# A change to a kernel

A Trainium2 kernel in raw Bass. Each change is traced through the code before it is run; then its result is given, and at the end why.

## The inputs

From the reference program:

~~~python
kernel_name = 'mk_hybrid_d1_jaxref_r4_53d7ef'
~~~

The reference program's inputs, by name, type and shape:

~~~text
L0_attn_a_X: float32 [2, 2048, 256]
L0_attn_a_ln1_w: float32 [2, 256]
L0_attn_a_ln1_b: float32 [2, 256]
L0_attn_a_ln2_w: float32 [2, 256]
L0_attn_a_ln2_b: float32 [2, 256]
L0_attn_a_WQ: float32 [2, 8, 256, 32]
L0_attn_a_WK: float32 [2, 8, 256, 32]
L0_attn_a_WV: float32 [2, 8, 256, 32]
L0_attn_a_gn_w: float32 [2, 256]
L0_attn_a_gn_b: float32 [2, 256]
L0_attn_a_WG: float32 [2, 256, 256]
L0_attn_a_WO: float32 [2, 256, 256]
L0_attn_a_ffn_w1: float32 [2, 256, 1024]
L0_attn_a_ffn_b1: float32 [2, 1024]
L0_attn_a_ffn_w2: float32 [2, 1024, 256]
L0_attn_a_ffn_b2: float32 [2, 256]
L0_attn_b_Wq: float32 [256, 256]
L0_attn_b_Wk: float32 [64, 256]
L0_attn_b_Wv: float32 [64, 256]
L0_attn_b_Wo: float32 [256, 256]
L0_attn_b_q_gain: float32 [16]
L0_attn_b_pair_mix: float32 [8, 2, 2]
L0_ffn_w_up: float32 [1024, 256]
L0_ffn_w_down: float32 [256, 1024]
~~~

## The kernel

This version passes the check below. Parts that the changes do not touch are left out, as marked.

~~~python
from contextlib import ExitStack
import numpy as np
import concourse.bass as bass
from concourse import mybir
F32 = mybir.dt.float32
F32R = mybir.dt.float32r
BF16 = mybir.dt.bfloat16
ALU = mybir.AluOpType
ACT = mybir.ActivationFunctionType
AX = mybir.AxisListType
P = 128
D = 256
KD = D // P
FF = 1024
MF = FF // P
B, S = 2, 2048
L = 2
T = B * S
NT = T // P
TB = 4
NB = NT // TB
BT = TB * P
EPS = 1e-5
# ... lines 24 to 29 left out
def skewed(eng, body, n, first=1, last=1):
# ... lines 31 to 41 left out
def high_half(nc, job):
    src, hi, _ = job
# ... lines 44 to 47 left out
def at_third(idx):
    return isinstance(idx, int) and idx == 3
def last_block(b):
    return isinstance(b, int) and b == NB
def final_block(b):
    return isinstance(b, int) and b == NB - 1
def after_last(b):
# ... lines 55 to 63 stand in the diff
        def sb(n, shape, dt=F32):
            return c.enter_context(nc.sbuf_tensor(f"{name}_{n}", shape, dt))
        own_sems = []
# ... lines 67 to 74 stand in the diff
        xn, xt, xt_hi, xt_lo, mv, scale = lane
        h = sb("h", [P, R, BT])
        h_hi = sb("h_hi", [P, R, BT], F32R)
        h_lo = sb("h_lo", [P, R, BT], F32R)
        if ternary:
            table_set = sb("table_set", [P, 1])
            h_sq = sb("h_sq", [P, MF + 2, BT])
            sq_sums = sb("sq_sums", [P, P])
            ones = sb("ones", [P, SEG])
# ... lines 84 to 93 stand in the diff
            h_dump = sb("abs_weights", [P, 2 * BT])
            below = sb("below", [P, BT])
# ... lines 96 to 98 left out
            all_ones = sb("all_ones", [P, P])
        if window is not None:
# ... lines 101 to 108 stand in the diff
        v_cleared = sem("v_cleared")
        v_summed, v_centred = sem("v_summed"), sem("v_centred")
# ... lines 111 to 123 left out
        added = sem("added")
# ... lines 125 to 140 left out
        y_full = sem("y_full")
        y_done = sem("y_done")
        in_loaded = [sem(f"in_loaded{k}") for k in range(2)]
# ... lines 144 to 149 stand in the diff
        TOTAL = NB + (next_norm is not None)
        MEASURED = TOTAL + (next_norm == "ternary")
        KNOWN = 2 if ready else 0
        BEGUN = 2 if begun else 1
        at_first, at_second = (3, 5) if ternary else (1, 4)
# ... lines 155 to 184 left out
        def to_do(b):
            return live(b, NB) and not done(b)
# ... lines 187 to 189 left out
        def _(sp):
# ... lines 191 to 227 left out
            if loads:
                sp.wait_ge(prefetched, 16 * len(loads))
        @block.gpsimd
        def _(pool):
            if retired:
                nc.clear_and_free_semaphores(retired)
# ... lines 234 to 237 left out
            pool.wait_ge(powers_set, 4 if ternary else 3)
            if make_ternary:
                nc.gpsimd.memset(all_ones[:, :], 1.0).then_inc(ones_set, 1)
            if ready:
                pool.sem_inc(work_done, KNOWN * (5 if ternary else 1))
# ... lines 243 to 252 left out
            def window_gain():
                gain = window["gain"]
                pool.wait_ge(prefetched, 16 * len(loads))
                nc.gpsimd.memset(gain[:, WH:WH + WKV], 1.0)
                apart(pool, pool_waited)
                nc.gpsimd.tensor_scalar(gain[:, 0:WH], gain[:, 0:WH], WD ** -0.5, None, ALU.mult).then_inc(gain_set, 1)
            def first_head_scales():
# ... lines 260 to 265 left out
                nc.gpsimd.tensor_tensor(rms[:, 2, :], rms[:, 1, :], window["gain"][:, :], ALU.mult).then_inc(head_scaled, 1)
# ... lines 267 to 280 left out
            def scales(b, k):
# ... lines 282 to 288 left out
                nc.gpsimd.tensor_scalar(work[:, 0, :], mv[:, k, :, 1], EPS, None, ALU.add).then_inc(work_done, 1)
# ... lines 290 to 292 left out
            def squared_scales(b, k):
# ... lines 294 to 297 left out
                nc.gpsimd.tensor_scalar(work[:, 0, :], var, EPS, None, ALU.add).then_inc(work_done, 1)
# ... lines 299 to 311 left out
            def plain_scale(b, k):
# ... lines 313 to 315 left out
                nc.gpsimd.tensor_scalar(work[:, 0, :], mv[:, k, :, 1], EPS, None, ALU.add).then_inc(work_done, 1)
# ... lines 317 to 333 left out
            def add_squares(b, m, par):
# ... lines 335 to 338 left out
                nc.gpsimd.tensor_tensor(both, both, h_sq[:, m + 1, :], ALU.add).then_inc(sq_added, 1)
            def rows_rms(b):
# ... lines 341 to 345 left out
                nc.gpsimd.tensor_scalar(rms[:, 1, :], rms[:, 0, :], 1e-8, None, ALU.add).then_inc(rms_work, 1)
# ... lines 347 to 352 stand in the diff
                    for t in range(TB):
                        last = nc.gpsimd.tensor_tensor(blk[:, t, :], blk[:, t, :], x_in[:, k % 2, t, :], ALU.add)
# ... lines 355 to 357 left out
                for t in range(TB):
                    last = nc.gpsimd.tensor_tensor(blk[:, t, :], blk[:, t, :], out_bias[:, :], ALU.add)
                last.then_inc(added, 1)
# ... lines 361 to 399 left out
        def _(dve):
# ... lines 401 to 442 left out
            def residual(b, k):
# ... lines 444 to 446 left out
                dve.wait_ge(inv_done if ternary else added, b + 1)
                for s in range(2):
                    dve.wait_ge(y_full, 2 * b + s + 1)
                    if not ternary:
                        two = rows(b, 2 * s, 2)
                        nc.vector.tensor_tensor(two, yp[k][s][:, :].rearrange("p (t d) -> p t d", t=2), two, ALU.add
                                                ).then_inc(y_done, 1)
                        continue
                    for t in (2 * s, 2 * s + 1):
                        one = rows(b, t).rearrange("p o d -> p (o d)")
# ... lines 457 to 462 stand in the diff
                nc.vector.tensor_reduce(v_sums[:, :, :], vw, axis=AX.X, op=ALU.add).then_inc(v_summed, 1)
                dve.wait_ge(v_summed, 1)
                for j in range(KD):
                    last = nc.vector.scalar_tensor_tensor(
                        out=vw[:, j, :, :], in0=v_sums[:, j, :].unsqueeze(2).to_broadcast([P, H, HD]),
                        scalar=-1.0 / HD, in1=vw[:, j, :, :], op0=ALU.mult, op1=ALU.add)
# ... lines 469 to 487 left out
            def mix_weights(step):
                wo, mix, out_hi, out_lo = window["wo"], window["mix"], window["out_hi"], window["out_lo"]
                for a in range(2):
                    if step == 0:
                        if a == 0:
                            dve.wait_ge(prefetched, 16 * len(loads))
                        nc.vector.tensor_scalar(mixed[:, 0, a, :], wo[:, 0, :], mix[:, 0, a:a + 1], None, ALU.mult
                                                ).then_inc(mix_first, 1)
                    if step == 1:
                        dve.wait_ge(mix_first, a + 1)
                        nc.vector.scalar_tensor_tensor(out=mixed[:, 1, a, :], in0=wo[:, 1, :],
                                                       scalar=mix[:, 1, a:a + 1], in1=mixed[:, 0, a, :],
                                                       op0=ALU.mult, op1=ALU.add).then_inc(mix_whole, 1)
# ... lines 501 to 507 left out
            def first_square_sums():
                dve.wait_ge(v_cleared, 1)
                dve.wait_ge(sq_done, 1)
                nc.vector.tensor_reduce(window["sq_sum"][:, :], window["sq"][:, :, :],
                                        axis=AX.X, op=ALU.add).then_inc(sq_sum_done, 1)
# ... lines 513 to 528 left out
            def first_pad():
                heads, rot = WH + WKV, window["rot"]
                dve.wait_ge(rot_done, 1)
                nc.vector.tensor_tensor(rot[:, 0, :, :], rot[:, 0, :, :], rot[:, 1, :, :], ALU.add).then_inc(rot_sum_done, 1)
# ... lines 533 to 564 left out
                    nc.vector.tensor_copy(window["masks"][:, v_, :, cols].rearrange("p h (u m) -> p h u m", u=PAIRS),
                                          window["win_masks"][:, 2 if c_ else v_, :, :].unsqueeze(2).to_broadcast(
                                              [P, 2, PAIRS, P]))
                if g == 3 and window is not None and m == 5:
                    nc.vector.tensor_copy(window["ident_b"][:, :, :], window["win_masks"][:, 3, :, :])
                if g == 3 and window is not None and m == 6:
                    nc.vector.tensor_copy(window["ident_r"][:, :], ident[:, :])
            def body(i):
                for k in range(2):
                    g = 2 * i + k
                    b = g - 2
                    for m in range(MF):
# ... lines 577 to 590 left out
                        if 1 <= m < 3 and unmeasured(g):
                            statistics(g, 2 * m - 2)
# ... lines 593 to 599 stand in the diff
                        if isinstance(g, int):
                            for_next_stage(step_of(g), m)
            if ready:
                dve.sem_inc(xt_ready, KD * BEGUN)
                dve.sem_inc(stats_done, KNOWN * TB)
                dve.sem_inc(mv_done, KNOWN)
                dve.sem_inc(xn_done, BEGUN)
# ... lines 607 to 612 stand in the diff
            def hidden(b, m):
                act.wait_ge(h_full, MF * b + m + 1)
                at_least(act, h_ready, MF * b + m - R + 1)
                if m == R - 1:
                    at_least(act, y_full, 2 * b)
# ... lines 618 to 624 left out
                nc.scalar.activation(h_hi[:, m % R, :], hp[m % 2][:, :], fn, bias=bias).then_inc(h_read, 1)
# ... lines 626 to 632 left out
            def inputs(b, j, k):
                act.wait_ge(tp_full, KD * b + j + 1)
                at_least(act, h_full, MF * (b - 1))
                if ternary:
                    nc.scalar.activation(xt_hi[:, k, j, :], tp[j][:, :], ACT.Copy).then_inc(xt_read, 1)
# ... lines 638 to 647 left out
            def sums_out(b):
                act.wait_ge(sums_full, b + 1)
                at_least(act, ms_full, b)
                nc.scalar.activation(sq_sums[:, :], sqp[:, 0:P], ACT.Copy, scale=1.0 / FF).then_inc(sums_moved, 1)
            def first_raw(n):
# ... lines 653 to 657 left out
                nc.scalar.activation(window["raw"][:, n, :], tp[0][:, 0:(WH + 2 * WKV) * WD], ACT.Copy).then_inc(raw_done, 1)
            def for_next_stage(g, m):
# ... lines 660 to 664 left out
                if g == 3 and m == 0 and halves:
                    act.wait_ge(prefetched, 16 * len(loads))
# ... lines 667 to 670 left out
                if g == 2 and m >= 4 and make_ternary:
                    if m == 4:
                        act.wait_ge(prefetched, 16 * len(loads))
                    else:
                        act.wait_ge(w_summed, m - 4)
                    j, half = m // 2 - 2, m % 2
# ... lines 677 to 704 left out
        def _(pe):
            up_passes = [(xt_hi, w) for w in up] + [(xt_lo, up[0])]
            down_passes = [(h_hi, w) for w in down] + [(h_lo, down[0])]
            def up_product(b, m, k):
# ... lines 709 to 712 left out
                for n, (j, x, w) in enumerate(todo):
                    last = nc.tensor.matmul(hp[m % 2][:, :], w[:, j, m * P:(m + 1) * P], x[:, k, j, :],
                                            start=(n == 0), stop=(n == len(todo) - 1))
                last.then_inc(h_full, 1)
            def down_product(b, m, k, between=None):
# ... lines 718 to 723 stand in the diff
                    for n, (x, w) in enumerate(down_passes):
                        last_pass = n == len(down_passes) - 1
                        last = nc.tensor.matmul(yp[k][t // 2][:, (t % 2) * D:(t % 2 + 1) * D],
# ... lines 727 to 729 left out
                    if m == MF - 1 and t % 2 == 1:
                        last.then_inc(y_full, 1)
# ... lines 732 to 774 left out
            def transpose_sums(b):
                pe.wait_ge(sums_moved, b + 1)
                nc.tensor.transpose(sqp[:, 0:P], sq_sums[:, :], ident[:, :]).then_inc(ms_full, 1)
            def first_project(n):
# ... lines 779 to 781 left out
                qkv = window["qkv"]
# ... lines 783 to 793 left out
            def made_before():
                if ready:
                    pe.sem_inc(tp_full, KD * BEGUN)
                if begun:
                    pe.sem_inc(h_full, MF)
                    pe.sem_inc(h_used, MF - 1)
                    pe.sem_inc(y_full, 2)
# ... lines 801 to 832 left out
H, HD = 8, 32
HG = 4
NG = H // HG
CPB = S // BT
def retention_tables():
    half = HD // 2
# ... lines 839 to 842 left out
    up = vec[None, :] ** power
# ... lines 844 to 848 left out
    rotary = np.stack([cos, sin], 1).reshape(S // P, P, 2, 2, HD).transpose(1, 0, 2, 3, 4)
    gamma = 1.0 - np.exp(np.linspace(np.log(1.0 / 32), np.log(1.0 / 128), H))
    p = np.arange(P, dtype=np.float64)[:, None]
    decay = np.repeat(gamma, HD)[None, :] ** -p
    group_eps = EPS * gamma[None, :] ** (-2.0 * p)
    row = np.arange(P)
    carry = np.stack([dup(vec)[row % HD] * gamma[HG * j + row // HD] ** P for j in range(NG)], 1)
    own = row[:, None] // HD == row[None, :] // HD
    state = carry[:, :, None] * own[:, None, :]
    causal = (row[None, :] >= row[:, None]).astype(np.float64)
# ... lines 859 to 865 stand in the diff
            return c.enter_context(nc.sbuf_tensor(f"{name}_{n}", shape, dt))
        own_sems = []
        def sem(n):
            own_sems.append(nc.alloc_semaphore(f"{name}_{n}"))
            return own_sems[-1]
# ... lines 871 to 877 left out
        minus_half = sb("minus_half", [P, 2 * H])
# ... lines 879 to 887 left out
        gt = sb("gate", [P, 2, KD, BT])
# ... lines 889 to 892 left out
        rstd = sb("rstd", [P, 2 * H])
# ... lines 894 to 902 stand in the diff
        hp = (pj[0], tr[0])
        next_y = (sc[:, 3, :], sc[:, 1, :])
        next_tp = (sc[:, 0, :], sc[:, 2, :])
        next_scaled, next_xn_done, next_tp_full = sem("next_scaled"), sem("next_xn_done"), sem("next_tp_full")
        next_xt_read, h_full, h_read = sem("next_xt_read"), sem("h_full"), sem("h_read")
        h_ready, h_used, next_y_full = sem("h_ready"), sem("h_used"), sem("next_y_full")
# ... lines 909 to 913 left out
        x_loaded = [sem(f"x_loaded{k}") for k in range(NB)] if first is not None else []
# ... lines 915 to 920 stand in the diff
        mv_done = sem("mv_done")
# ... lines 922 to 942 left out
        y_full = sem("y_full")
# ... lines 944 to 960 left out
        NH = NT // 2
        AHEAD = 2 * TB
        HALVES = {(1, 5): 0, (1, 6): 1, (1, 7): 2, (N, 1): 3, (N, 2): 4, (N, 3): 5, (N, 5): 6, (N, 6): 7}
        block = c.enter_context(nc.Block(no_gpsimd_drain=True))
# ... lines 965 to 967 left out
        def rows(i, at, t, n=1):
# ... lines 969 to 974 left out
        def _(sp):
            if first is not None:
                for t in range(TB):
                    sp.dma_start(X[:, t, :], first["x"][P * t:P * (t + 1), :]).then_inc(tile_loaded[t], 16)
# ... lines 979 to 991 left out
            sp.wait_ge(prefetched, 16 * len(loads))
        @block.gpsimd
        def _(pool):
            if retired:
                nc.clear_and_free_semaphores(retired)
            nc.gpsimd.memset(minus_half[:, :], -0.5).then_inc(consts_set, 1)
# ... lines 998 to 1005 left out
            def scales(b, at):
# ... lines 1007 to 1012 left out
                nc.gpsimd.tensor_scalar(work[:, 0, kinds - 1, :], var, EPS, None, ALU.add).then_inc(eps_added, 1)
# ... lines 1014 to 1029 left out
            def first_scale(b):
                pool.wait_ge(mv_done, b + 1)
                apart(pool, pool_waited)
                nc.gpsimd.tensor_scalar(work[:, 0, 0, :], mv[:, b, :, 1], 1.0 if first is None else 1.0 + EPS,
                                        EPS if first is None else EPS * EPS, ALU.mult, ALU.add).then_inc(eps_added, 1)
# ... lines 1035 to 1037 left out
            def scale_in_place(b):
                apart(pool, pool_waited)
                nc.gpsimd.tensor_scalar(work[:, 0, 1, :], mv[:, b, :, 1], EPS, None, ALU.add).then_inc(eps_added, 1)
# ... lines 1041 to 1050 left out
            def second_scale():
# ... lines 1052 to 1055 left out
                nc.gpsimd.tensor_scalar(work[:, 0, 0, :], mv[:, 1, :, 1], EPS, None, ALU.add).then_inc(eps_added, 1)
# ... lines 1057 to 1059 left out
            def rotary_sum(n, at):
                pool.wait_ge(qk_read, n + 1)
                r, whole_ = at % 2, qk[:, at % TB, :, :, :]
                nc.gpsimd.tensor_tensor(whole_, whole_, qk_sin[:, r, :, :, :], ALU.add).then_inc(qk_done, 1)
            def group_rstd(q, at):
                pool.wait_ge(var_done, q + 1)
                at_least(pool, yn_done, q)
                nc.gpsimd.tensor_tensor(rstd[:, :], sums[:, 1, :], minus_half[:, :], ALU.pow).then_inc(rstd_done, 1)
# ... lines 1068 to 1071 left out
            def gated(q, at):
                pool.wait_ge(yt_read, q + 1)
                half = at % 2
# ... lines 1075 to 1101 left out
        def _(dve):
            def centre_values():
                vw = first["values"].rearrange("p k (h d) -> p k h d", h=H)
                dve.wait_ge(qkv_loaded, 16)
                nc.vector.tensor_reduce(v_sums[:, :, :], vw, axis=AX.X, op=ALU.add).then_inc(v_summed, 1)
# ... lines 1107 to 1157 left out
            def masked(n, at):
# ... lines 1159 to 1161 left out
                else:
                    dve.wait_ge(y_full, n)
# ... lines 1164 to 1168 left out
            def values(n, at):
                dve.wait_ge(v_full, n + 1)
                at_least(dve, y_full, n - 1)
                nc.vector.tensor_tensor(v[:, at % 2, :, :].rearrange("p h d -> p (h d)"), vp, decay[:, :], ALU.mult
                                        ).then_inc(v_done, 1)
            def next_state(n, at):
# ... lines 1175 to 1177 left out
                nc.vector.tensor_tensor(state_in[:, :, :], kv[:, 0:NG * HD].rearrange("p (j e) -> p j e", j=NG),
                                        own_state[:, par, :, :], ALU.add).then_inc(in_done, 1)
# ... lines 1180 to 1186 left out
            def square_sums(q):
                dve.wait_ge(sq_done, q + 1)
                at_least(dve, rstd_done, q)
                nc.vector.tensor_reduce(sums[:, 0, :], y_sq[:, :, :].rearrange("p t (h d) -> p (t h) d", h=H),
                                        axis=AX.X, op=ALU.add).then_inc(sq_sum_done, 1)
# ... lines 1192 to 1226 left out
            def hidden_low(m):
                dve.wait_ge(h_read, m + 1)
# ... lines 1229 to 1239 stand in the diff
                square_sums(NH - 2)
                gated_low(NH - 3)
# ... lines 1242 to 1253 left out
                residual(NH - 1, i, NH - 1 - 4 * i)
                next_input_low(0)
# ... lines 1256 to 1262 stand in the diff
                    return
                if fresh(b) or (after_last(b) and i == N):
# ... lines 1265 to 1269 left out
            def body(i):
# ... lines 1271 to 1273 left out
                for k in range(U):
# ... lines 1275 to 1321 left out
                    if isinstance(i, int) and (i, k) in HALVES:
                        dve.wait_ge(hi_done, HALVES[i, k] + 1)
                        low_half(nc, halves[HALVES[i, k]])
            if first is None:
# ... lines 1326 to 1331 stand in the diff
            def normalise(b, i, at):
                act.wait_ge(scale_done, b + 1)
# ... lines 1334 to 1362 left out
            def gates(b, m, at):
                act.wait_ge(g_full, KD * b + m + 1)
                at_least(act, gy_done, 2 * (b - 1))
                nc.scalar.activation(gt[:, at % 2, m, :], pj[1][:, :], ACT.Silu).then_inc(g_done, 1)
            def columns_out(n, at):
                act.wait_ge(y_full, n + 1)
# ... lines 1369 to 1392 left out
            def hidden(m):
# ... lines 1394 to 1398 left out
                nc.scalar.activation(h_hi[:, m % R, :], hp[m % 2][:, :], ACT.Silu, bias=bias).then_inc(h_read, 1)
# ... lines 1400 to 1430 left out
            def next_high(i, k):
                if isinstance(i, int) and (i, k) in HALVES:
                    act.wait_ge(prefetched, 16 * len(loads))
                    high_half(nc, halves[HALVES[i, k]]).then_inc(hi_done, 1)
            def body(i):
# ... lines 1436 to 1438 left out
                for k in range(U):
# ... lines 1440 to 1446 left out
                    if t % 2 == 0:
                        half = (k - AHEAD - 4) // 2
# ... lines 1449 to 1455 left out
                        half = (k - AHEAD - 6) // 2
# ... lines 1457 to 1466 left out
                    else:
# ... lines 1468 to 1479 left out
                        half = (k - AHEAD - 5) // 2
# ... lines 1481 to 1504 left out
        def _(pe):
# ... lines 1506 to 1516 left out
            def project_heads(n, b, at):
# ... lines 1518 to 1523 left out
                three(pj[0][:, :], tokens(at), lambda a, j: qkv[a][:, j, 0:2 * D], KD if halved else None
                      ).then_inc(qk_full, 1)
# ... lines 1526 to 1531 stand in the diff
            def gate_product(b, m, g, at):
# ... lines 1533 to 1551 left out
            def transpose_heads(n, at):
                pe.wait_ge(qk_done, n + 1)
                at_least(pe, tq_done, n)
                for f in range(2):
                    for j in range(NG):
                        col = (f * NG + j) * P
                        last = nc.tensor.transpose(
                            tr[0][:, col:col + P],
# ... lines 1560 to 1565 stand in the diff
                at_least(pe, y_moved, n - 1)
                at_least(pe, in_done, n - 1)
                at_least(pe, y_done, n - 1)
                for j in range(NG):
                    for h in range(HG):
                        strip = slice(HD * h, HD * (h + 1))
                        last = nc.tensor.matmul(sc[:, h, j * P:(j + 1) * P], qkt[strip, at % 2, 1, j, :],
                                                qkt[strip, at % 2, 0, j, :], start=True, stop=True)
                last.then_inc(sc_full, 1)
            def chunk_out(n, at):
# ... lines 1576 to 1598 left out
                last.then_inc(y_full, 1)
# ... lines 1600 to 1644 left out
            def down_product(m):
                pe.wait_ge(h_ready, m + 1)
                passes = [(h_hi, next_down[0]), (h_hi, next_down[1]), (h_lo, next_down[0])]
                for t in range(TB):
# ... lines 1649 to 1653 left out
                    if m == MF - 1 and t % 2 == 1:
                        last.then_inc(next_y_full, 1)
# ... lines 1656 to 1693 left out
            def body(i):
# ... lines 1695 to 1697 left out
                for k in range(U):
# ... lines 1699 to 1717 left out
                    else:
                        half = (k - AHEAD - 7) // 2
                        if live(4 * i + half, NH):
                            out_product(4 * i + half)
                        half = (k - AHEAD - 5) // 2
# ... lines 1723 to 1732 left out
WH, WKV, WD = 16, 4, 16
# ... lines 1734 to 1738 left out
def window_tables():
    half = WD // 2
# ... lines 1741 to 1747 left out
    own, before = np.where(m <= n, 0.0, MASKED), np.where(m > n, 0.0, MASKED)
    none = np.full((P, WIN), MASKED)
    kinds = [np.concatenate(x, 1) for x in ((own, none), (own, before), (before, own))]
    kinds.append(np.tile(np.eye(WIN), (2, 2)))
# ... lines 1752 to 1758 stand in the diff
        def sb(n, shape, dt=F32):
            return c.enter_context(nc.sbuf_tensor(f"{name}_{n}", shape, dt))
        own_sems = []
        def sem(n):
            own_sems.append(nc.alloc_semaphore(f"{name}_{n}"))
            return own_sems[-1]
        NH = WH + WKV
# ... lines 1766 to 1771 left out
        next_xn, _, lane_hi, lane_lo, next_mv, next_scale = lane
# ... lines 1773 to 1780 left out
        y_cols = sb("y_cols", [P, NC * PAIRS, P])
        inv = sb("inv", [P, 2, NC * PAIRS * WKV])
# ... lines 1783 to 1793 stand in the diff
            sem(f"next_{n}") for n in ("stats_done", "mv_done", "work_done", "scale_done", "xn_done", "tp_full", "hi_done"))
        stats_done = sem("stats_done")
# ... lines 1796 to 1824 left out
        y_full = sem("y_full")
# ... lines 1826 to 1838 left out
        block = c.enter_context(nc.Block(no_gpsimd_drain=True))
# ... lines 1840 to 1863 left out
        def _(pool):
            if retired:
                nc.clear_and_free_semaphores(retired)
# ... lines 1867 to 1876 left out
            def next_scales():
# ... lines 1878 to 1880 left out
                nc.gpsimd.tensor_scalar(next_work[:, 0, :], var, EPS, None, ALU.add).then_inc(next_work_done, 1)
# ... lines 1882 to 1895 left out
            def norm_scale(n, k):
# ... lines 1897 to 1899 left out
                nc.gpsimd.tensor_scalar(work[:, :], mv[:, k % 2, 1:2], EPS, None, ALU.add).then_inc(eps_added, 1)
# ... lines 1901 to 1903 left out
            def values(n, k):
                r = k % R
                pool.wait_ge(raw_done, n + 1)
                at_least(pool, y_full, n - 1)
                v_cols = raw[:, k % 2, NH * WD:QKV].rearrange("p (g d) -> p g d", g=WKV)
                apart(pool, pool_waited)
                nc.gpsimd.tensor_copy(v_odd[:, r, :, 0:WD], v_cols).then_inc(v_work, 1)
                pool.wait_ge(v_work, 2 * n + 1)
                apart(pool, pool_waited)
                nc.gpsimd.tensor_copy(v_even[0:WIN, r, :, 0:WD], v_cols[0:WIN]).then_inc(v_work, 1)
                pool.wait_ge(v_work, 2 * n + 2)
                apart(pool, pool_waited)
                nc.gpsimd.tensor_copy(v_even[WIN:P, (r + 2) % R, :, 0:WD], v_cols[WIN:P]).then_inc(v_done, 1)
                pool.wait_ge(v_done, n + 1)
            def head_scales(n):
# ... lines 1919 to 1923 left out
                nc.gpsimd.tensor_tensor(rms[:, 2, :], rms[:, 1, :], gain[:, :], ALU.mult).then_inc(rms_done, 1)
# ... lines 1925 to 1950 left out
        def _(dve):
# ... lines 1952 to 1955 left out
            for ready in (rot_done, rot_sum_done):
                dve.sem_inc(ready, 1)
            for ready in (stats_done, mv_done, xn_done):
                dve.sem_inc(ready, TB)
# ... lines 1960 to 2126 left out
        def _(act):
# ... lines 2128 to 2225 left out
        def _(pe):
# ... lines 2227 to 2263 left out
            def transpose_keys(n, k):
# ... lines 2265 to 2267 left out
                nc.tensor.transpose(tr[:, D:D + P], padded[:, k % 2, 2 * PAIRS, :, :].rearrange("p g d -> p (g d)"),
                                    ident[:, :]).then_inc(tk_full, 1)
# ... lines 2270 to 2316 left out
            def weighted(n, k):
# ... lines 2318 to 2330 left out
                last.then_inc(y_full, 1)
# ... lines 2332 to 2345 left out
            def out_product(n):
# ... lines 2347 to 2352 left out
                three(pj[:, 0:D], lambda a, j: ys[a][:, j, :, :].rearrange("p c n -> p (c n)"),
                      lambda b, j: out_w[b][:, j, :]).then_inc(wo_full, 1)
# ... lines 2355 to 2413 left out
def hybrid_block(nc, d, out):
    x_blocks = d["x"].rearrange("(b q) d -> b q d", q=BT)
    out_blocks = out.rearrange("(b q) d -> b q d", q=BT)
    with nc.cleanup_on_exit(), ExitStack() as ctx:
        def sb(n, shape, dt=F32, at=ctx):
            return at.enter_context(nc.sbuf_tensor(n, shape, dt))
        def pair(n, shape, at):
# ... lines 2421 to 2426 stand in the diff
        ident = kept["ident"]
        xn = sb("xn", [P, TB, D])
        xt = sb("xt", [P, KD, BT])
        xt_hi = sb("xt_hi", [P, 2, KD, BT], F32R)
        xt_lo = sb("xt_lo", [P, 2, KD, BT], F32R)
        lane = (xn, xt, xt_hi, xt_lo, sb("mean_var", [P, 2, TB, 2]), sb("scale", [P, 2, TB]))
        up_t = sb("up_ternary", [P, KD, FF], F32R)
        down_t = sb("down_ternary", [P, MF, D], F32R)
# ... lines 2435 to 2446 left out
        win_stage, at = {}, 0
# ... lines 2448 to 2457 left out
        with ExitStack() as c:
            tabs = {n: sb(n, list(d[n].shape), at=c)
                    for n in ("rotary", "decay", "group_eps", "carry", "state_decay", "causal")}
            qkv = pair("qkv", [P, KD, 3 * D], c)
            gate = pair("gate", [P, KD, D], c)
            out_w = pair("out_w", [P, KD, D], c)
            up = pair("up", [P, KD, FF], c)
            down = pair("down", [P, MF, D], c)
# ... lines 2466 to 2474 left out
            values = [st[0][0][:, :, 2 * D:3 * D] for st in ret_stages]
            early = [(whole(kept[n]), d[n]) for n in ("ident", "ln1")]
            tables = [(whole(t), d[n]) for n, t in (*tabs.items(), *kept.items()) if n not in ("ident", "ln1")]
            flat = "p k n -> p (k n)"
            make_ternary = [(st[0].rearrange(flat), whole(t).rearrange(flat))
                            for st, t in zip(ternary_stages, (up_t, down_t))]
            for_hidden = (staging[:, 0:4 * BT].rearrange("p (r n) -> p r n", n=BT),
                          up_t[:, :, :].rearrange("p k (r n) -> p (k r) n", n=BT),
                          down_t[:, :, :].rearrange("p (r m) n -> p r (m n)", r=4))
# ... lines 2484 to 2502 stand in the diff
        gain = staging[:, gain_at:gain_at + WH + WKV]
        NH = WH + WKV
        for_window = dict(masks=sb("win_masks", [P, 2, 2, NC * PAIRS * P], BF16), ident_b=sb("win_ident_b", [P, 2, P], BF16),
                          ident_r=sb("win_ident_r", [P, P], F32R), minus_half=sb("win_minus_half", [P, NH]),
                          padded=sb("win_padded", [P, 2, NH // WKV, WKV, SEG]), kt=sb("win_kt", [P, 4, 4, WIN]),
# ... lines 2508 to 2522 stand in the diff
    def a(n):
# ... lines 2524 to 2532 left out
    return dict(
        x=a("X").reshape(T, D),
        ln1=on_partitions(a("ln1_w"), a("ln1_b")),
        ln2=on_partitions(a("ln2_w"), a("ln2_b")),
        gn=on_partitions(a("gn_w"), a("gn_b")),
# ... lines 2538 to 2546 left out
        ident=np.eye(P, dtype=np.float32),
# ... lines 2548 to 2560 left out
~~~

## The check

Each version is built for the chip and then run in the instruction-level simulator with its race detector on. The run must end, and the outputs must be finite and agree with the reference within bounds. A version can fail by a data race, a semaphore race, a deadlock, NaN or inf, wrong values, a read of memory that it has not written, or a refusal by the build. The simulator fills memory that was never written with NaN and refuses most reads of bytes that still belong to an earlier tile. The race detector takes semaphore waits and drains, with what follows from them, as order. Queue order serves between TensorE's matmuls and transposes, except in the row-tile case below; on another engine it does not order a compute instruction's write after an earlier compute instruction's read, whatever the distance. It also counts as data races, when nothing orders them, two engines on one PSUM bank and 32-partition quadrant, reads included; two matmuls from different row tiles of one tiling mode into one bank and quadrant; and two Pool instructions in which different Q7 cores both read or both write the same 16 partitions, the cores being counted from each operand's start partition. A wait on an engine's compute instruction covers its earlier compute instructions. Most reads of SBUF or PSUM bytes last written under another tensor's name are refused, padding included.

## Change 1, to the kernel above

~~~diff
--- before.py
+++ after.py
@@ -55,9 +55,9 @@
     return isinstance(b, int) and b > NB
 def at_start(idx):
     return isinstance(idx, int) and idx == 0
-def ffn(nc, name, X, ident, lane, *, up, down, norm=None, hidden_bias=None, out_bias=None,
+def ffn(nc, name, X, ident, lane, psum, *, up, down, norm=None, hidden_bias=None, out_bias=None,
         first_input=None, out_dram=None, loads=(), halves=(), values=None, make_ternary=(), window=None,
-        next_norm=None, ready=True, begun=False, retired=()):
+        next_norm=None, ready=True, begun=False, retired=(), owed=None):
     ternary = norm is None
     R = 4
     with ExitStack() as c:
@@ -67,8 +67,9 @@
         def sem(n):
             own_sems.append(nc.alloc_semaphore(f"{name}_{n}"))
             return own_sems[-1]
-        def bank(n):
-            return c.enter_context(nc.psum_tensor(f"{name}_{n}", [P, BT], F32))
+        banks = iter(range(8))
+        def bank():
+            return psum[:, next(banks), :]
         stats = sb("stats", [P, TB, 6])
         work = sb("scale_work", [P, 3, TB])
         powers = sb("powers", [P, 3, TB])
@@ -84,10 +85,10 @@
             ms = sb("mean_square", [P, TB])
             rms = sb("rms", [P, 2, TB])
             inv_rms = sb("inv_rms", [P, 2, TB])
-            sqp = bank("sqp")
-            tp = [bank("tp0")] * KD
+            sqp = bank()
+            tp = [bank()] * KD
         else:
-            tp = [bank(f"tp{k}") for k in range(KD)]
+            tp = [bank() for k in range(KD)]
         if values is not None:
             v_sums = sb("v_weight_sums", [P, KD, H])
         if make_ternary:
@@ -101,8 +102,8 @@
             mixed = sb("mixed", [P, 2, 2, D])
         if first_input is not None:
             x_in = sb("x_in", [P, 2, TB, D])
-        hp = [bank(f"hp{k}") for k in range(2)]
-        yp = [[bank(f"yp{k}{s}") for s in range(2)] for k in range(2)]
+        hp = [bank() for k in range(2)]
+        yp = [[bank() for s in range(2)] for k in range(2)]
         pool_waited, dve_waited = sem("pool_waited"), sem("dve_waited")
         prefetched = sem("prefetched")
         hi_done = sem("hi_done")
@@ -144,6 +145,8 @@
         stored = [sem(f"stored{k}") for k in range(2)]
         stored_last = [sem(f"stored_last{t}") for t in range(TB)]
         bias_in = sem("bias_in")
+        owed_done = sem("owed_done")
+        OWED = {"begun": ((yp[1][1], 0), (yp[0][1], 2)), "last": ((yp[1][0], NT - TB), (yp[1][1], NT - TB + 2))}
         N = NB // 2
         YD = TB if ternary else 2
         block = c.enter_context(nc.Block(no_gpsimd_drain=True))
@@ -347,6 +350,8 @@
             def add_constants(b, i, k):
                 pool.wait_ge(xn_done, b + 1)
                 blk = rows(b, 0, TB)
+                if owed is not None and at_start(b):
+                    pool.wait_ge(owed_done, 2)
                 if first_input is not None:
                     pool.wait_ge(in_loaded[k % 2], 16 * (i + k // 2 + 1))
                     apart(pool, pool_waited)
@@ -457,6 +462,14 @@
                         nc.vector.scalar_tensor_tensor(out=one, in0=yp[k][s][:, (t % 2) * D:(t % 2 + 1) * D],
                                                        scalar=inv_rms[:, k, t:t + 1], in1=one,
                                                        op0=ALU.mult, op1=ALU.add).then_inc(y_done, 1)
+            def owed_residual():
+                for out, t in OWED[owed]:
+                    two = X[:, t:t + 2, :]
+                    nc.vector.tensor_tensor(two, out[:, :].rearrange("p (t d) -> p t d", t=2), two, ALU.add
+                                            ).then_inc(owed_done, 1)
+            def last_sums_left():
+                dve.wait_ge(added, NB)
+                dve.wait_ge(y_full, 2 * NB)
             def centre_values():
                 vw = values.rearrange("p k (h d) -> p k h d", h=H)
                 dve.wait_ge(prefetched, 16 * len(loads))
@@ -593,7 +606,9 @@
                             statistics(g, 2 * m - 1)
                             if m == 2:
                                 aggregate(g, k)
-                        if m == 3 and not ternary and to_do(b - 1):
+                        if m == 3 and not ternary and final_block(b - 1):
+                            last_sums_left()
+                        elif m == 3 and not ternary and to_do(b - 1):
                             residual(b - 1, 1 - k)
                         if m == 5 and ternary and live(b - 1, NB):
                             mean_square(b - 1)
@@ -607,6 +622,8 @@
             if begun:
                 dve.sem_inc(h_ready, MF)
                 dve.sem_inc(y_done, YD)
+            if owed is not None:
+                owed_residual()
             skewed(dve, body, N, first=3 if begun else 2, last=2)
         @block.scalar
         def _(act):
@@ -718,6 +735,8 @@
                 pe.wait_ge(h_ready, MF * b + m + 1)
                 if m == 0:
                     at_least(pe, y_done, YD * (b - 1))
+                    if owed is not None and isinstance(b, int) and b == 1:
+                        pe.wait_ge(owed_done, 2)
                 for t in range(TB):
                     if t == TB // 2 and between is not None:
                         between()
@@ -859,7 +878,7 @@
     return {k: np.ascontiguousarray(v, np.float32) for k, v in
             dict(rotary=rotary, decay=decay, group_eps=group_eps, carry=carry, state_decay=state,
                  causal=causal).items()}
-def retention(nc, name, X, ident, lane, *, qkv, gate, out_w, norm, gn, rotary, decay, group_eps, carry, state_decay,
+def retention(nc, name, X, ident, lane, psum, *, qkv, gate, out_w, norm, gn, rotary, decay, group_eps, carry, state_decay,
               causal, next_up, next_down, next_bias, scratch, loads=(), halves=(), next_norm=None, first=None, retired=()):
     with ExitStack() as c:
         def sb(n, shape, dt=F32):
@@ -894,9 +913,9 @@
         yt = sb("yt", [P, KD, HT])
         gy_hi = sb("gy_hi", [P, KD, HT], F32R)
         gy_lo = sb("gy_lo", [P, KD, HT], F32R)
-        tr = [c.enter_context(nc.psum_tensor(f"{name}_tr{k}", [P, BT], F32)) for k in range(2)]
-        pj = [c.enter_context(nc.psum_tensor(f"{name}_pj{k}", [P, BT], F32)) for k in range(2)]
-        sc = c.enter_context(nc.psum_tensor(f"{name}_sc", [P, HG, BT], F32))
+        tr = [psum[:, k, :] for k in range(2)]
+        pj = [psum[:, 2 + k, :] for k in range(2)]
+        sc = psum[:, 4:4 + HG, :]
         yp, kv, back, vp = (sc[:, h, HT:2 * HT] for h in range(HG))
         R = 4
         h, h_hi, h_lo = scratch
@@ -915,6 +934,7 @@
         tile_loaded = [sem(f"tile_loaded{t}") for t in range(TB)] if first is not None else []
         rotary_loaded, first_scaled, gate_loaded = sem("rotary_loaded"), sem("first_scaled"), sem("gate_loaded")
         x_done = sem("x_done")
+        owed_done = sem("owed_done")
         pool_waited, dve_waited = sem("pool_waited"), sem("dve_waited")
         consts_set = sem("consts_set")
         stats_done = sem("stats_done")
@@ -1229,11 +1249,12 @@
                 at_least(dve, h_used, m - R + 1)
                 nc.vector.tensor_tensor(h_lo[:, m % R, :], h[:, m % R, :], h_hi[:, m % R, :].bitcast(F32), ALU.subtract
                                         ).then_inc(h_ready, 1)
-            def next_residual():
-                for s in range(2):
-                    dve.wait_ge(next_y_full, s + 1)
-                    two = X[:, 2 * s:2 * s + 2, :]
-                    nc.vector.tensor_tensor(two, next_y[s].rearrange("p (t d) -> p t d", t=2), two, ALU.add)
+            def owed_residual():
+                for half in (1, 0):
+                    at = NT - TB + 2 * half
+                    two = X[:, at:at + 2, :]
+                    nc.vector.tensor_tensor(two, sc[:, 2 + half, :].rearrange("p (t d) -> p t d", t=2), two, ALU.add
+                                            ).then_inc(owed_done, 1)
             def drain(i):
                 next_state(NT - 2, NT - 2)
                 masked(NT - 1, NT - 1)
@@ -1256,7 +1277,7 @@
                 next_input_low(1)
                 hidden_low(6)
                 hidden_low(7)
-                next_residual()
+                dve.wait_ge(next_y_full, 2)
             def next_statistics(i, k):
                 b, t = 2 * i + k // TB, k % TB
                 if at_start(i) and k >= TB:
@@ -1326,6 +1347,7 @@
                 dve.sem_inc(xt_ready, KD)
                 dve.sem_inc(stats_done, TB)
                 dve.sem_inc(mv_done, 1)
+                owed_residual()
             skewed(dve, body, N, first=2, last=2)
         @block.scalar
         def _(act):
@@ -1526,6 +1548,8 @@
             def project_values(n, at):
                 if at_start(n) and first is not None:
                     pe.wait_ge(own_lo_done, 3)
+                if at_start(n) and first is None:
+                    pe.wait_ge(owed_done, 1)
                 at_least(pe, v_done, n)
                 at_least(pe, pr_done, n - 1)
                 three(vp, tokens(at), lambda a, j: qkv[a][:, j, 2 * D:3 * D]).then_inc(v_full, 1)
@@ -1560,6 +1584,8 @@
                             qk[:, at % TB, f, HG * j:HG * (j + 1), :].rearrange("p h d -> p (h d)"), ident[:, :])
                 last.then_inc(tq_full, 1)
             def scores(n, at):
+                if at_start(n) and first is None:
+                    pe.wait_ge(owed_done, 2)
                 pe.wait_ge(tq_done, n + 1)
                 pe.wait_ge(v_done, n + 1)
                 at_least(pe, pr_done, n)
@@ -1752,7 +1778,7 @@
     at = (np.arange(P) % SEG)[:, None] + SEG * np.arange(WIN // SEG)[None, :]
     mask = np.stack([kind[at] for kind in kinds], 1)
     return {"win_rotary": np.ascontiguousarray(tab, np.float32), "win_masks": mask.astype(np.float32)}
-def window_attention(nc, name, X, ident, lane, *, qkv, out_w, gain, win_rotary, masks, ident_b, ident_r, minus_half,
+def window_attention(nc, name, X, ident, lane, psum, *, qkv, out_w, gain, win_rotary, masks, ident_b, ident_r, minus_half,
                      padded, kt, v_odd, v_even, raw, sq, sq_sum, rms, rot, retired=()):
     R = 4
     with ExitStack() as c:
@@ -1783,11 +1809,8 @@
         yn = sb("yn", [P, NC, PAIRS * WKV * WD])
         yt_hi = sb("yt_hi", [P, 2, NC, WIN], F32R)
         yt_lo = sb("yt_lo", [P, 2, NC, WIN], F32R)
-        sc = c.enter_context(nc.psum_tensor(f"{name}_sc", [P, WKV, BT], F32))
-        wide = c.enter_context(nc.psum_tensor(f"{name}_wide", [P, BT], F32))
-        tp = c.enter_context(nc.psum_tensor(f"{name}_tp", [P, BT], F32))
-        pj = c.enter_context(nc.psum_tensor(f"{name}_pj", [P, BT], F32))
-        tr = c.enter_context(nc.psum_tensor(f"{name}_tr", [P, BT], F32))
+        sc = psum[:, 0:WKV, :]
+        wide, tp, pj, tr = (psum[:, WKV + k, :] for k in range(4))
         pool_waited, dve_waited = sem("pool_waited"), sem("dve_waited")
         powers_set = sem("powers_set")
         next_stats_done, next_mv_done, next_work_done, next_scale_done, next_xn_done, next_tp_full, next_hi_done = (
@@ -2421,6 +2444,7 @@
             return [sb(f"{n}_{half}", shape, F32R, at) for half in ("hi", "lo")]
         def whole(t):
             return t[tuple(slice(None) for _ in t.shape)]
+        psum = ctx.enter_context(nc.psum_tensor("psum", [P, 8, BT], F32))
         X = sb("X", [P, NT, D])
         staging = sb("staging", [P, 2 * KD * FF])
         kept = {n: sb(f"c_{n}", list(d[n].shape)) for n in ("ident", "ln1", "ln2", "gn", "b1", "b2")}
@@ -2484,19 +2508,19 @@
             used = ()
             for layer in range(L):
                 last = layer == L - 1
-                used = retention(nc, f"ret{layer}", X, ident, lane, qkv=qkv, gate=gate, out_w=out_w,
+                used = retention(nc, f"ret{layer}", X, ident, lane, psum, qkv=qkv, gate=gate, out_w=out_w,
                           norm=kept["ln1"][:, layer], gn=kept["gn"][:, layer], loads=ffn_stages[layer],
                           halves=ffn_halves[layer], next_norm=kept["ln2"][:, layer],
                           next_up=up, next_down=down, next_bias=kept["b1"][:, layer], scratch=for_hidden,
                           retired=used, first=None if layer else dict(x=d["x"], early=early, weights=ret_stages[0], tables=tables,
                                                         halves=ret_halves[0], values=values[0]), **tabs)
-                used = ffn(nc, f"ffn{layer}", X, ident, lane, retired=used, up=up, down=down, norm=kept["ln2"][:, layer],
+                used = ffn(nc, f"ffn{layer}", X, ident, lane, psum, retired=used, up=up, down=down, norm=kept["ln2"][:, layer],
                     hidden_bias=kept["b1"][:, layer], out_bias=kept["b2"][:, layer],
                     first_input=x_blocks if last else None,
                     loads=ternary_stages if last else ret_stages[layer + 1],
                     halves=() if last else ret_halves[layer + 1], values=None if last else values[layer + 1],
                     make_ternary=make_ternary if last else (),
-                    next_norm="ternary" if last else kept["ln1"][:, layer + 1], begun=True)
+                    next_norm="ternary" if last else kept["ln1"][:, layer + 1], begun=True, owed="begun")
         win_qkv = pair("win_qkv", [P, KD, (WH + 2 * WKV) * WD], ctx)
         win_out = pair("win_out", [P, 2, D], ctx)
         gain_at = sum(int(np.prod(win_stage[n][1].shape[1:])) for n in ("win_wqkv", "win_wo", "pair_mix"))
@@ -2508,15 +2532,15 @@
                           v_odd=sb("win_v_odd", [P, 4, WKV, SEG]), v_even=sb("win_v_even", [P, 4, WKV, SEG]),
                           raw=sb("win_raw", [P, 2, (WH + 2 * WKV) * WD]), sq=sb("win_sq", [P, NH, WD + 1]),
                           sq_sum=sb("win_sq_sum", [P, NH]), rms=sb("win_rms", [P, 3, NH]), rot=sb("win_rot", [P, 2, NH, WD]))
-        used = ffn(nc, "ternary_ffn0", X, ident, lane, retired=used, up=(up_t,), down=(down_t,), loads=list(win_stage.values()),
+        used = ffn(nc, "ternary_ffn0", X, ident, lane, psum, retired=used, owed="last", up=(up_t,), down=(down_t,), loads=list(win_stage.values()),
             halves=[(win_stage["win_wqkv"][0][:, j, :], win_qkv[0][:, j, :], win_qkv[1][:, j, :]) for j in range(KD)],
             window=dict(wo=win_stage["win_wo"][0], mix=win_stage["pair_mix"][0], out_hi=win_out[0],
                         out_lo=win_out[1], gain=gain, win_masks=win_stage["win_masks"][0], qkv=win_qkv,
                         rotary=win_stage["win_rotary"][0], **for_window),
             next_norm="window")
-        used = window_attention(nc, "wa", X, ident, lane, retired=used, qkv=win_qkv, out_w=win_out, gain=gain,
+        used = window_attention(nc, "wa", X, ident, lane, psum, retired=used, qkv=win_qkv, out_w=win_out, gain=gain,
                          win_rotary=win_stage["win_rotary"][0], **for_window)
-        ffn(nc, "ternary_ffn1", X, ident, lane, retired=used, up=(up_t,), down=(down_t,), out_dram=out_blocks)
+        ffn(nc, "ternary_ffn1", X, ident, lane, psum, retired=used, up=(up_t,), down=(down_t,), out_dram=out_blocks)
 def lay_out(i):
     def get(n):
         return np.asarray(i[n])
~~~

### Trace

1. Hunks in order.
- `ffn`, `retention`, `window_attention` take `psum`; `ffn` takes `owed`.
- `bank()` returns `psum[:, next(banks), :]`. Plain ffn: tp 0,1; hp 2,3; yp[0] 4,5; yp[1] 6,7. Ternary: sqp 0, tp 1, the rest alike.
- New `owed_done`, `OWED`: "begun" = (bank 7, rows 0:2), (bank 5, rows 2:4); "last" = (bank 6, rows 28:30), (bank 7, rows 30:32).
- Pool `add_constants` waits `owed_done` 2 at b = 0.
- DVE `owed_residual`, `last_sums_left`; the last block's `residual` is dropped in plain ffn; `owed_residual` is called ahead of `skewed`.
- PE `down_product` waits `owed_done` 2 at b == 1, m == 0.
- retention: tr 0,1; pj 2,3; sc 4..7. `next_residual` becomes a wait on `next_y_full`; its own `owed_residual` reads sc[:,3] (bank 7) then sc[:,2] (bank 6); PE waits in `project_values` and `scores`.
- window: sc 0..3, wide 4, tp 5, pj 6, tr 7.
- `hybrid_block`: one `psum` [128, 8, 512] fp32; `owed="begun"` for ffn0/1, `owed="last"` for ternary_ffn0.

2. Numbers. T = 4096, NT = 32, NB = 8, N = 4, NT − TB = 28. PSUM: 8 × 512 × 4 = 16384 bytes per partition, the whole 16 KiB, equal to the eight banks each stage took before. Both ffn kinds draw 2 + 2 + 4 = 8 banks, so `next(banks)` is not exhausted. Each slice starts on a bank, so no matmul output spans two. All stages now use the one name `psum`, so carried sums are read under the name they were written under.

3. Is the data the right data at each handover?
- retention to ffn: `next_y = (sc[:, 3, :], sc[:, 1, :])` = banks 7, 5, formerly added to rows 2s:2s+2. "begun" reads yp[1][1] = bank 7 into rows 0:2 and yp[0][1] = bank 5 into rows 2:4. These match.
- ffn to next stage: the last block is 7, written to `yp[k][t // 2]` with k = 7 % 2 = 1, consistent with `residual(b - 1, 1 - k)` at b = 8, g = 10, k = 0. Bank 6 holds tiles 28,29 and bank 7 tiles 30,31. Retention: half 1 gives at = 30, sc[:,3] = bank 7; half 0 gives at = 28, bank 6. "last" lists the same pairs.
- The condition `final_block(b - 1)` needs an int: b = 8 means i = 5, one of the peeled last trips with `last=2` and N = 4; `skewed` itself is left out.
- Each `tensor_tensor` has one PSUM input and one SBUF input on VectorE, which is legal.

4. Producer side. Retention ends with `dve.wait_ge(next_y_full, 2)`, ffn with `dve.wait_ge(added, NB)` and `dve.wait_ge(y_full, 2 * NB)` = 16. The same DVE queue then runs `owed_residual`, so the matmul writes and Pool's `added` writes to rows 28:32 precede it by those waits. The add order (bias first, sums later) is as in `residual`. The dropped residual's `y_done` increments 15, 16: the printed wait is `YD * (b - 1)`, at most 12. Other waiters on `y_done` in ffn are not printed.

5. ffn with "begun": who else touches banks 7 and 5 and rows 0:4?
- `begun` skips block 0. Block 1 has k = 1, writes banks 6, 7; `pe.wait_ge(owed_done, 2)` at b == 1 stands before it. With `first=3` on DVE, b = 1 is at i = 1, an int if PE peels likewise; PE's call is left out.
- Block 2 writes banks 4, 5 later on the PE queue, after that wait.
- Early transposes and up products use banks 0..3, disjoint from 5 and 7.
- Pool adds bias to rows 0:4 after `pool.wait_ge(owed_done, 2)`. Before, the block boundary gave that order; this line now does.
- DVE reads rows 0:4 again for the next norm's statistics near g = 8, after waits on `added`, which Pool raises after its `owed_done` wait. `MEASURED` statistics at g = 8 read block 0 presumably, not block 7, so the unfinished rows 28:32 are not measured in this stage; `rows` and `statistics` are left out.

6. ternary_ffn0 with "last": banks 6, 7, rows 28:32.
- Not `begun`: block 0 has k = 0 and writes banks 4, 5; block 1 writes 6, 7 after the b == 1 wait. sqp and tp sit in banks 0, 1, hp in 2, 3. The banks are closed by that PE wait.
- Rows 28:32 are read by `statistics(7, …)` on DVE and by the normalise of block 7. Is the DVE read ordered after the DVE write? `dve.wait_ge(y_full, 2 * b + s + 1)` for block 1 follows PE matmuls issued after `owed_done` ≥ 2. `residual(1)` runs at g = 4 or thereabouts, ahead of g = 7, so the chain holds. The ternary call site is left out.
- `add_constants` in a ternary stage, if called, only waits for a count DVE reaches with no waits of its own: no cycle.

7. retention layer 1: banks 7 then 6.
- `yp, kv, back, vp` = banks 4, 5, 6, 7, upper halves. `vp` is written in `project_values`, after `owed_done` ≥ 1, which is the bank 7 read, done first by `(1, 0)`.
- `scores` writes in each of banks 4..7 after `owed_done` ≥ 2. `back` (bank 6) and `kv`, `yp` belong to steps downstream of the scores by their names; their lines are left out.
- ACT or DVE reads of banks 6, 7 follow PE increments after those waits (`values` waits `v_full`). The DVE read of `vp` and the second owed read are on one engine and different banks.
- tr and pj (0..3) are free at once.
- Rows 28:32 are read for block 7 statistics far later, after DVE waits on `v_full`, `y_full` that descend from `owed_done` ≥ 2.
- `next_tp`, `next_y` are used only at the drain.

8. Semaphore `owed_done`. One incrementer, DVE, two increments. The wait for 1 is met by the first instruction of the only engine incrementing; the Trainium skill page "PSUM — Partial Sum Buffer" gives VectorE a strict FIFO queue, and the increments ride on the engine instructions. It is allocated through `sem`, so it is retired with the rest. One more semaphore per stage against the 256 on the core, of which some are reserved; the total cannot be formed from the printed lines. Layer 0 never increments it and never waits, both guarded by `first is None`.

9. Accumulation bits. Bank use within a stage keeps its relative layout, and no matmul flag changes. Carried banks are only read by DVE before the next matmul into them.

10. Stages without debt. ternary_ffn0 keeps all residuals (`not ternary` guards the drop), so window attention and ternary_ffn1 owe nothing. ffn0 is paid by ret1, ffn1 by ternary_ffn0, each retention by its ffn. Every dropped add has one payer.

11. Weighing. No printed line leaves an access unordered, and bank and row mappings agree at all three handovers. The riskiest new access is retention's read of bank 6 in `owed_residual`, closed by `pe.wait_ge(owed_done, 2)` in `scores`; an unprinted earlier use of `back` would show as a data race. On the printed lines the version is expected to pass.

Verdict before the run: it passes the check (chance of passing: 73 in 100).

### Result

The version passed the check. It also gave the right result on a Trainium2 chip.

## Why change 1 passed

A near version read memory that it had not written, or went out of bounds:

~~~text
RuntimeError: Attempt to read data for psum tensor ffn0_yp11 (id: 13) accessed memory that's potentially conflicting with
  - ret0_sc (line 917, 
~~~

From that version to this one (the hunks that bear on the fault; 7 others are left out):

~~~diff
--- before.py
+++ after.py
@@ -68,6 +68,7 @@
             own_sems.append(nc.alloc_semaphore(f"{name}_{n}"))
             return own_sems[-1]
-        def bank(n):
-            return c.enter_context(nc.psum_tensor(f"{name}_{n}", [P, BT], F32))
+        banks = iter(range(8))
+        def bank():
+            return psum[:, next(banks), :]
         stats = sb("stats", [P, TB, 6])
         work = sb("scale_work", [P, 3, TB])
@@ -102,6 +103,6 @@
         if first_input is not None:
             x_in = sb("x_in", [P, 2, TB, D])
-        hp = [bank(f"hp{k}") for k in range(2)]
-        yp = [[bank(f"yp{k}{s}") for s in range(2)] for k in range(2)]
+        hp = [bank() for k in range(2)]
+        yp = [[bank() for s in range(2)] for k in range(2)]
         pool_waited, dve_waited = sem("pool_waited"), sem("dve_waited")
         prefetched = sem("prefetched")
@@ -913,7 +914,7 @@
         gy_hi = sb("gy_hi", [P, KD, HT], F32R)
         gy_lo = sb("gy_lo", [P, KD, HT], F32R)
-        tr = [c.enter_context(nc.psum_tensor(f"{name}_tr{k}", [P, BT], F32)) for k in range(2)]
-        pj = [c.enter_context(nc.psum_tensor(f"{name}_pj{k}", [P, BT], F32)) for k in range(2)]
-        sc = c.enter_context(nc.psum_tensor(f"{name}_sc", [P, HG, BT], F32))
+        tr = [psum[:, k, :] for k in range(2)]
+        pj = [psum[:, 2 + k, :] for k in range(2)]
+        sc = psum[:, 4:4 + HG, :]
         yp, kv, back, vp = (sc[:, h, HT:2 * HT] for h in range(HG))
         R = 4
@@ -2447,4 +2445,5 @@
         def whole(t):
             return t[tuple(slice(None) for _ in t.shape)]
+        psum = ctx.enter_context(nc.psum_tensor("psum", [P, 8, BT], F32))
         X = sb("X", [P, NT, D])
         staging = sb("staging", [P, 2 * KD * FF])
@@ -2510,5 +2509,5 @@
             for layer in range(L):
                 last = layer == L - 1
-                used = retention(nc, f"ret{layer}", X, ident, lane, qkv=qkv, gate=gate, out_w=out_w,
+                used = retention(nc, f"ret{layer}", X, ident, lane, psum, qkv=qkv, gate=gate, out_w=out_w,
                           norm=kept["ln1"][:, layer], gn=kept["gn"][:, layer], loads=ffn_stages[layer],
                           halves=ffn_halves[layer], next_norm=kept["ln2"][:, layer],
@@ -2516,5 +2515,5 @@
                           retired=used, first=None if layer else dict(x=d["x"], early=early, weights=ret_stages[0], tables=tables,
                                                         halves=ret_halves[0], values=values[0]), **tabs)
-                used = ffn(nc, f"ffn{layer}", X, ident, lane, retired=used, up=up, down=down, norm=kept["ln2"][:, layer],
+                used = ffn(nc, f"ffn{layer}", X, ident, lane, psum, retired=used, up=up, down=down, norm=kept["ln2"][:, layer],
                     hidden_bias=kept["b1"][:, layer], out_bias=kept["b2"][:, layer],
                     first_input=x_blocks if last else None,
~~~

The change defers a residual add across a stage boundary, so one stage reads PSUM bytes that the previous stage's matmuls wrote. The rule that decides the case is the check's own: most reads of SBUF or PSUM bytes last written under another tensor's name are refused.

In the near version each stage allocated its own tensors. Retention wrote `next_y = (sc[:, 3, :], sc[:, 1, :])` under `ret0_sc`, and `owed_residual` in ffn0 began with `OWED["begun"]`'s first pair, `(yp[1][1], 0)`, allocated as `bank(f"yp{k}{s}")`. The message names that pair: a read of `ffn0_yp11` conflicting with `ret0_sc`. The kernel before the change had the same per-stage tensors, but `next_residual` read `next_y` inside retention, under the writer's name.

This version allocates one `psum` of `[P, 8, BT]` in `hybrid_block` and slices it. `sc = psum[:, 4:4 + HG, :]` puts `next_y` in banks 7 and 5; `bank()` gives `yp[1][1]` bank 7 and `yp[0][1]` bank 5, after two banks for `tp` (or `sqp` and `tp`) and two for `hp`. Name and address both agree.

Reuse of the carried banks is held by `pe.wait_ge(owed_done, 2)` in `down_product` and `scores`, and by `pe.wait_ge(owed_done, 1)` in `project_values`. Whether the near version would have been right on a chip: not run.

The trace in hindsight. Steps 2 and 3 decided it: one name `psum` for carried sums, and matching banks and rows at each handover. Step 8 was false in two small points that did not bear on the result: `window_attention` gets no `owed_done`, so not every stage has one more semaphore, and "Layer 0 never increments it and never waits" holds for `ret0` only, since `ffn0` has `owed="begun"` and both increments and waits on its own `owed_done`. Step 3 (int `b` = 8), step 5 (PE's peeling, `statistics` reading block 0 "presumably"), step 6 (`residual(1)` "at g = 4 or thereabouts") and step 7 (`back`, `kv`, `yp` judged "by their names") rested on left-out lines. The pass settles those doubts as to races and values for this run. Step 11 ranked the bank 6 read as riskiest, while the near version broke on the tensor name, which step 2 closed in one sentence.

To carry over. When a read of PSUM sums is moved into the next stage, check that writer and reader slice the same allocated tensor at the same bank, and that the next matmul into that bank is ordered after the moved read.
